# A change to a kernel

A Trainium2 kernel in raw Bass. Each change is traced through the code before it is run; then its result is given, and at the end why.

## The inputs

From the reference program:

~~~python
kernel_name = 'mk_flamingo_gated_d1_seqx_r4_7b7fe6'
~~~

The reference program's inputs, by name, type and shape:

~~~text
x: float32 [2, 1024, 256]
ctx_768: float32 [2, 154, 192]
g_xattn: float32 [1]
g_ffn: float32 [1]
L0_xattn_Wq: float32 [256, 1024]
L0_xattn_Wk: float32 [192, 1024]
L0_xattn_Wv: float32 [192, 1024]
L0_xattn_Wo: float32 [1024, 256]
L0_xattn_bo: float32 [256]
L0_ffn_ln_gamma: float32 [256]
L0_ffn_ln_beta: float32 [256]
L0_ffn_router_w: float32 [8, 256]
L0_ffn_gate_up_w: float32 [8, 1024, 256]
L0_ffn_down_w: float32 [8, 256, 512]
~~~

## The kernel

This version passes the check below. Parts that the changes do not touch are left out, as marked.

~~~python
from contextlib import ExitStack
import concourse.bass as bass
from concourse import mybir
ALU = mybir.AluOpType
ACT = mybir.ActivationFunctionType
F32 = mybir.dt.float32
F32R = mybir.dt.float32r
BF16 = mybir.dt.bfloat16
I32 = mybir.dt.int32
U32 = mybir.dt.uint32
U16 = mybir.dt.uint16
AX_X = mybir.AxisListType.X
# ... lines 13 to 16 left out
def at_least(eng, sem, value):
    if not isinstance(value, int) or value > 0:
        eng.wait_ge(sem, value)
def pick(buf, t):
    if isinstance(t, int):
        return buf[:, t, :]
    return buf[:, bass.ds(t, 1), :].rearrange("p a d -> p (a d)")
def pick_cols(buf, t, col, n):
    if isinstance(t, int):
        return buf[:, t, col:col + n]
    return buf[:, bass.ds(t, 1), col:col + n].rearrange("p a d -> p (a d)")
def gated_xattn_moe(nc, x, ctxT, g_x, g_f, Wq, Wk, Wv, Wo, bo, gamma, beta, rwT, guT, dnT, out):
# ... lines 29 to 43 left out
    TPI, GPI = 4, 2
    UPI = UPT * TPI
    NI = NT // TPI
# ... lines 47 to 72 left out
    with ExitStack() as ctx:
# ... lines 74 to 80 left out
        queue = nc.dram_tensor("expert_queue", [E * REG + P, RW], F32)
        s = {}
        for name in ("ones const ctx_in wv_in wq_in wo_in small_in tanh wq_hi wq_lo kp k_hi k_lo vp vdone "
                     "out0 out0_q xf xfT_ps logits lg_read lsh ex chosen pos_ps pos_read row_sb rows_q gated pads_q picked "
# ... lines 85 to 96 left out
        order = sb("order", [P, E], U16)
# ... lines 98 to 118 left out
        def expert_at(sp, rank):
            return sp.value_load(order[0:1, rank:rank + 1] if isinstance(rank, int) else order[0:1, bass.ds(rank, 1)], min_val=0, max_val=E - 1)
# ... lines 121 to 126 left out
        def load_rows(sp, i, p, free=True):
            j = RT * i + p
            r = sp.value_load(table[0:1, 1, bass.ds(j, 1)] if not isinstance(j, int) else table[0:1, 1, j:j + 1], min_val=0, max_val=DUMMY // P)
# ... lines 130 to 151 left out
        with ExitStack() as actx:
# ... lines 153 to 177 left out
            cnt1 = asb("cnt1", [P, E]); cnti = asb("cnti", [P, E], I32); tiles = asb("tiles", [P, E]); key = asb("key", [P, E])
# ... lines 179 to 186 left out
            before = asb("before", [P, P], BF16)
# ... lines 188 to 197 left out
            oT_hi = asb("oT_hi", [P, INNER // P, P], F32R)
            oT_lo = asb("oT_lo", [P, INNER // P, P], F32R)
            probs = [None] * 4
            probs[0] = asb("probs0", [P, PW])
            probs[3] = asb("probs3", [P, PW])
            asb("gap2", [P, GAPS[1]])
            k_hi = asb("k_hi", [P, B, H // 2, 2 * NKB], F32R)
            wq_hi = asb("wq_hi", [P, KD, INNER], F32R)
            rows = asb("rows", [P, 2, TPI, RW])
            zrow = asb("zrow", [P, RW])
            gamma_b = asb("gamma_b", [P, D]); beta_b = asb("beta_b", [P, D])
            psum_row = asb("psum_row", [P, 2, H])
            rsum = asb("rsum", [P, H // 2])
            nmax = asb("nmax", [P, 4, HQ])
            mv = asb("mv", [P, 2, 2, 2]); stat6 = asb("stat6", [P, 2, 2, 6])
            rstd = asb("rstd", [P, 2, 2]); vare = asb("vare", [P, 2, 2])
            asb("gap3", [P, GAPS[2]])
            vdiag[1] = asb("vdiag1", [P, H // HQ, VC])
            with ExitStack() as early:
                wk = early.enter_context(nc.sbuf_tensor("wk", [CK, 2, INNER], F32))
            q_hi[1] = asb("q_hi1", [P, H // 2, GT], F32R)
            xT_hi = asb("xT_hi", [P, KD, GT], F32R)
            xT_lo = asb("xT_lo", [P, KD, GT], F32R)
            wo_lo = asb("wo_lo", [P, INNER // P, D], F32R)
            pT = [asb(f"pT{n}", [P, NBLK, P]) for n in range(2)]
            for n in (1, 2):
                probs[n] = asb(f"probs{n}", [P, PW])
            bo_b = asb("bo_b", [P, D])
            asb("gap4", [P, GAPS[3]])
            with ExitStack() as early:
                wq_raw = early.enter_context(nc.sbuf_tensor("wq_raw", [P, KD, INNER], F32))
            q_lo[1] = asb("q_lo1", [P, H // 2, GT], F32R)
            q_lo[0] = asb("q_lo0", [P, H // 2, GT], F32R)
            wq_lo = asb("wq_lo", [P, KD, INNER], F32R)
            xn = asb("xn", [P, 2, D])
            block = actx.enter_context(nc.Block())
            WARMING = 34
            JOB_SLOT = {0: 0, 1: 1, 2: 2, 4: 3, 5: 4}
            JOB_BANK = [0, 1, 0, 0, 1]
            FIRST_BANK = [0, 1, 0, 1, 0]
            TURN, LOGIT, COUNT = 9, 10, 14
            def count_unit(i):
                return COUNT - 1 if isinstance(i, int) and i == NI - 1 else COUNT
            LG0 = 2 * P
            def tile_at(i, n):
                k, r = divmod(n, TPI)
                return (r // 2) * (SEQ // P) + 2 * (i + k) + r % 2
            def two_tiles(i, b):
                first = b * (SEQ // P) + 2 * (i - 1)
                return x1[:, first:first + 2, :] if isinstance(i, int) else x1[:, bass.ds(first, 2), :]
            zero_keys = ((slice(DH, P), slice(0, NKB)), (slice(0, DH), slice(NKB, 2 * NKB)))
            @block.sync
            def _(sp):
                for b in range(B):
                    sp.dma_start(ctx_pad[:, b, :, P:P + NKB], ctxT[b].rearrange("(c p) k -> p c k", p=CK)).then_inc(s["ctx_in"], 16)
                for m in range(2):
                    half = slice(m * INNER // 2, (m + 1) * INNER // 2)
                    sp.dma_start(wk[:, :, half], Wk.rearrange("(c p) n -> p c n", p=CK)[:, :, half]).then_inc(s["wk_in"][m], 16)
                for n in (0, 2, 1, 3):
                    sp.dma_start(x1[:, 4 * n:4 * n + 4, :], x.rearrange("b (t p) d -> p (b t) d", p=P)[:, 4 * n:4 * n + 4, :]).then_inc(s["x_in"][n], 16)
                    if n == 0:
                        sp.dma_start(wv[:, :, :], Wv.rearrange("(c p) n -> p c n", p=CK)).then_inc(s["wv_in"], 16)
                        sp.dma_start(wq_raw[:, :, :], Wq.rearrange("(c p) n -> p c n", p=P)).then_inc(s["wq_in"], 16)
                for dst, src in ((gx, g_x), (gf, g_f), (bo_b, bo), (gamma_b, gamma), (beta_b, beta)):
                    sp.dma_start(dst[:, :], src.partition_broadcast(P)).then_inc(s["small_in"], 16)
                sp.dma_start(rw[:, :, :], rwT.rearrange("(c p) e -> p c e", p=P)).then_inc(s["small_in"], 16)
                sp.dma_start(wo_raw[:, :, :], Wo.rearrange("(c p) n -> p c n", p=P)).then_inc(s["wo_in"], 16)
                sp.wait_ge(s["zero"], 1)
                sp.dma_start(queue[DUMMY:DUMMY + P, :], zrow[:, :]).then_inc(s["zero_q"], 16)
                sp.dma_start(out[N:N + P, :], zrow[:, 0:D]).then_inc(s["zero_q"], 16)
                def send_output(i):
                    sp.wait_ge(s["out0"], 2 * (i + 1))
                    for b in range(B):
                        dst = out[bass.ds((b * (SEQ // P) + 2 * i) * P, 2 * P), :].rearrange("(t p) d -> p t d", p=P)
                        sp.dma_start(dst, out0[:, 2 * b:2 * b + 2, :]).then_inc(s["out0_q"], 16)
                with sp.Fori(0, NI - 2) as i:
                    send_output(i)
                sp.wait_ge(s["lead"], 1)
                sp.wait_ge(s["scores"][1], UPI * (NI - 1) + 8)
                sp.wait_ge(s["proj"][4], GPI * NI)
                lead_expert = sp.value_load(lead_no[0:1, 0:1], min_val=0, max_val=E - 1)
                for n in range(3):
                    load_part(sp, 0, lead_expert, n)
                for p in range(2):
                    r = sp.value_load(lead_row[0:1, p:p + 1], min_val=0, max_val=DUMMY // P)
                    sp.dma_start(xq[p][:, :], queue[bass.ds(r * P, P), :]).then_inc(s["xq_in"][p], 16)
                send_output(NI - 2)
                def load_parts(parts):
                    for rank, n in parts:
                        load_part(sp, rank, expert_at(sp, rank), n)
                sp.wait_ge(s["order"], 1)
                sp.wait_ge(s["scores"][1], UPI * NI)
                load_parts([(1, n) for n in range(3)])
                sp.wait_ge(s["table_a"], 1)
                sp.wait_ge(s["rows_q"], 16 * 2 * (NT - TPI))
                for j in range(UNROLLED):
                    if j + 2 == NA:
                        sp.wait_ge(s["table"], 1)
                        sp.wait_ge(s["rows_q"], 16 * 2 * NT)
                        sp.wait_ge(s["pads_q"], 16 * E)
                        sp.wait_ge(s["zero_q"], 32)
                    load_rows(sp, *divmod(j + 2, RT))
                    if j == 0:
                        sp.wait_ge(s["pv"], UPI * NI)
                    if j == 3:
                        sp.wait_ge(s["y"], NT)
                    if j == COUNT_SLOT + 1:
                        sp.wait_ge(s["pads"], 1)
                        for e in range(E):
                            first = sp.value_load(pad[0:1, e:e + 1], min_val=0, max_val=DUMMY - P)
                            sp.dma_start(queue[bass.ds(first, P), :], zrow[:, :]).then_inc(s["pads_q"], 16)
                    if j == NA - 1:
                        send_output(NI - 1)
                    if j == NA + 1:
                        sp.wait_ge(s["out0_q"], 32 * NI)
                    load_parts(LOADS.get(j, ()))
                with sp.Fori(UNROLLED // RT, LOOPS) as i:
                    for p in range(RT):
                        load_rows(sp, i + (p + 2) // RT, (p + 2) % RT)
                for j in range(RT * LOOPS + 2, MT):
                    load_rows(sp, *divmod(j, RT))
            @block.gpsimd
            def _(pool):
                nc.gpsimd.memset(ones[:, :], 1.0).then_inc(s["ones"], 1)
                nc.gpsimd.memset(ctx_pad[:, :, :, 0:P], 0.0)
                nc.gpsimd.memset(ctx_pad[:, :, :, P + NKB:], 0.0).then_inc(s["const"], 1)
                nc.gpsimd.memset(ident[:, :], 0.0)
                nc.gpsimd.memset(before[:, :], 1.0)
                nc.gpsimd.memset(neg_half[:, :], -0.5)
                nc.gpsimd.memset(eps[:, :], LN_EPS)
                nc.gpsimd.memset(base_cnt[:, :], 0.0)
                nc.gpsimd.iota(token_no[:, :], [[P, NT]], base=0, channel_multiplier=1)
                nc.gpsimd.iota(tie_rank[:, :, :], [[0, TPI], [-1, E]], base=E, channel_multiplier=0, allow_small_or_imprecise_dtypes=True)
                nc.gpsimd.iota(region0[:, :, :], [[0, TPI], [REG, E]], base=0, channel_multiplier=0, allow_small_or_imprecise_dtypes=True)
                nc.gpsimd.drain()
                nc.gpsimd.affine_select(out=ident[:, :], in_=ident[:, :], compare_op=ALU.not_equal, fill=1.0,
                                        base=0, pattern=[[-1, P]], channel_multiplier=1)
                nc.gpsimd.affine_select(out=before[:, :], in_=before[:, :], compare_op=ALU.is_gt, fill=0.0,
                                        base=0, pattern=[[1, P]], channel_multiplier=-1).then_inc(s["const"], 1)
                nc.gpsimd.iota(slot_no[:, :], [[1, MT]], base=0, channel_multiplier=0, allow_small_or_imprecise_dtypes=True)
                nc.gpsimd.iota(expert_no[:, :], [[1, E]], base=0, channel_multiplier=0, allow_small_or_imprecise_dtypes=True)
                def rstd_step(i, par):
                    g = GPI * i + par
                    pool.wait_ge(s["xstat"], g + 1)
                    nc.gpsimd.tensor_tensor(vare[:, par, :], mv[:, par, :, 1], eps[:, 0:2], ALU.add)
                    nc.gpsimd.drain()
                    nc.gpsimd.tensor_tensor(rstd[:, par, :], vare[:, par, :], neg_half[:, 0:2], ALU.pow).then_inc(s["xrstd"], 1)
                nc.gpsimd.drain()
                for half, keys in zero_keys:
                    nc.gpsimd.memset(k_lo[half, :, :, keys].bitcast(F32), 0.0).then_inc(s["k_zero"], 1)
                    nc.gpsimd.drain()
                rstd_step(0, 0)
                rstd_step(0, 1)
                pool.wait_ge(s["tanh"], 1)
                nc.gpsimd.tensor_scalar(bo_b[:, :], bo_b[:, :], tgx[:, 0:1], None, ALU.mult)
                nc.gpsimd.drain()
                def add_bias(i, gl):
                    pool.wait_ge(s["xn"], GPI * i + gl + 1)
                    for j in range(2):
                        tile = pick(x1, tile_at(i, 2 * gl + j))
                        last = nc.gpsimd.tensor_tensor(tile, tile, bo_b[:, :], ALU.add)
                    last.then_inc(s["xres"], 1)
                add_bias(0, 0)
                add_bias(0, 1)
                pool.wait_ge(s["wo_in"], 16)
                for c in range(4):
                    part = slice(2 * c, 2 * c + 2)
                    nc.gpsimd.tensor_copy(wo_hi[:, part, :], wo_raw[:, part, :]).then_inc(s["wo_split"], 1)
                    pool.wait_ge(s["wo_split"], 2 * c + 1)
                    nc.gpsimd.tensor_tensor(wo_lo[:, part, :], wo_raw[:, part, :], wo_hi[:, part, :].bitcast(F32), ALU.subtract).then_inc(s["wo_split"], 1)
                def route_rstd(i, k, b):
                    two = slice(2 * b, 2 * b + 2)
                    pool.wait_ge(s[("stat1", "stat2")[k]][b], i)
                    nc.gpsimd.tensor_tensor(vare_b[:, k, two], mv_b[:, k, two, 1], eps[:, 0:2], ALU.add).then_inc(s["var"][2 * k + b], 1)
                    pool.wait_ge(s["var"][2 * k + b], i)
                    nc.gpsimd.tensor_tensor(rstd_b[:, k, two], vare_b[:, k, two], neg_half[:, 0:2], ALU.pow).then_inc(s["rstd"][2 * k + b], 1)
                def first_norm(i, b):
                    route_rstd(i, 0, b)
                    nc.gpsimd.drain()
                    two, shape = slice(2 * b, 2 * b + 2), [P, 2, D]
                    nc.gpsimd.tensor_tensor(xin[:, two, :], two_tiles(i, b), mv_b[:, 0, two, 0:1].to_broadcast(shape), ALU.subtract)
                    nc.gpsimd.drain()
                    nc.gpsimd.tensor_tensor(xin[:, two, :], xin[:, two, :], rstd_b[:, 0, two].unsqueeze(2).to_broadcast(shape), ALU.mult).then_inc(s["xin"][b], 1)
                def second_norm(i, b):
                    route_rstd(i, 1, b)
                    nc.gpsimd.drain()
                    for j in (2 * b, 2 * b + 1):
                        nc.gpsimd.tensor_scalar(xf[:, j, :], xin[:, j, :], mv_b[:, 1, j, 0:1], rstd_b[:, 1, j:j + 1], ALU.subtract, ALU.mult)
                    nc.gpsimd.drain()
                    two, shape = slice(2 * b, 2 * b + 2), [P, 2, D]
                    nc.gpsimd.tensor_tensor(xf[:, two, :], xf[:, two, :], gamma_b[:, :].unsqueeze(1).to_broadcast(shape), ALU.mult)
                    nc.gpsimd.drain()
                    nc.gpsimd.tensor_tensor(xf[:, two, :], xf[:, two, :], beta_b[:, :].unsqueeze(1).to_broadcast(shape), ALU.add).then_inc(s["xf"], 1)
                def number_tokens(i):
                    of_batch = token_no[:, :].rearrange("p (b t) -> p b t", b=B)
                    first = 2 * (i - 1)
                    of_batch = of_batch[:, :, first:first + 2] if isinstance(i, int) else of_batch[:, :, bass.ds(first, 2)]
                    for k in range(2):
                        last = nc.gpsimd.tensor_copy(rows[:, k, :, D:RW].bitcast(I32).rearrange("p (b t) o -> p b (t o)", b=B), of_batch)
                    last.then_inc(s["rows_made"], 1)
                def gated_rows(i):
                    pool.wait_ge(s["chosen"], i)
                    at_least(pool, s["rows_q"], 16 * 2 * TPI * (i - 1))
                    for k in range(2):
                        for j in range(TPI):
                            if k == 0 and j == 0:
                                nc.gpsimd.tensor_tensor(rows[:, 0, 0, 0:D], xf[:, 0, :], gate[:, 0, 0:1].to_broadcast([P, D]), ALU.mult)
                                continue
# ... lines 406 to 449 stand in the diff
                    pool.wait_ge(s["xq_in"][p % 2], 16 * ((RT // 2) * i + p // 2 + 1))
                    at_least(pool, s["e_idx"], j - 2 * RT + 1 if static else j - RT + 1)
                    nc.gpsimd.tensor_tensor(tok[j % (2 * RT) if static else p][:, :], xq[p % 2][:, D:RW].bitcast(U32), no_offset[:, :],
                                            ALU.add).then_inc(s["e_tok"], 1)
                def scatter_add(i, p):
                    j = RT * i + p
                    static = isinstance(j, int) and j < UNROLLED
                    pool.wait_ge(s["e_ysb"], j + 1)
                    pool.wait_ge(s["e_tok"], j + 1)
                    at_least(pool, s["e_add"], 16 * j)
                    nc.gpsimd.tensor_tensor(to_row[:, :], tok[j % (2 * RT) if static else p][:, :], no_offset[:, :], ALU.add).then_inc(s["e_idx"], 1)
                    nc.gpsimd.drain()
                    nc.gpsimd.indirect_dma_start(out[:, :], bass.IndirectOffsetOnAxis(to_row[:, 0:1], 0), yq[p][:, :], None,
                                                 compute_op=ALU.add).then_inc(s["e_add"], 16)
                pool.wait_ge(s["xq_in"][0], 16)
                nc.gpsimd.memset(no_offset[:, :], 0)
                nc.gpsimd.drain()
                tokens(0, 0)
                tokens(0, 1)
                pool.wait_ge(s["rows_q"], 16 * 2 * TPI * (NI - 2))
                number_tokens(NI - 1)
                nc.gpsimd.drain()
                route_rstd(NI, 0, 0)
                pool.wait_ge(s["gated"], 1)
                send_rows(NI - 1, 0)
                route_rstd(NI, 1, 0)
                pool.wait_ge(s["gated"], 2)
                send_rows(NI - 1, 1)
                split_low_pool(pool, 1, 0)
                split_low_pool(pool, 1, 1)
                pool.wait_ge(s["rows_q"], 16 * 2 * (NT - TPI))
                number_tokens(NI)
                nc.gpsimd.drain()
                route_rstd(NI, 0, 1)
                tokens(0, 2)
                route_rstd(NI, 1, 1)
                pool.wait_ge(s["out0_q"], 32 * (NI - 1))
                pool.wait_ge(s["zero_q"], 32)
                def slot(i, p):
                    if not (isinstance(i, int) and RT * i + p + 2 >= MT):
                        tokens(i + (p + 2) // RT, (p + 2) % RT)
                    scatter_add(i, p)
                scatter_add(0, 0)
                for j in range(1, COUNT_SLOT):
                    slot(*divmod(j, RT))
                pool.wait_ge(s["gated"], 3)
                tokens(*divmod(COUNT_SLOT + 2, RT))
                send_rows(NI, 0)
                tokens(*divmod(COUNT_SLOT + 3, RT))
                pool.wait_ge(s["gated"], 4)
                send_rows(NI, 1)
                scatter_add(*divmod(COUNT_SLOT, RT))
                tokens(*divmod(COUNT_SLOT + 4, RT))
                scatter_add(*divmod(COUNT_SLOT + 1, RT))
                tokens(*divmod(COUNT_SLOT + 5, RT))
                scatter_add(*divmod(COUNT_SLOT + 2, RT))
                scatter_add(*divmod(COUNT_SLOT + 3, RT))
                for j in range(COUNT_SLOT + 4, UNROLLED):
                    if j == NA:
                        pool.wait_ge(s["out0_q"], 32 * NI)
                    slot(*divmod(j, RT))
                with pool.Fori(UNROLLED // RT, LOOPS) as i:
                    for p in range(RT):
                        slot(i, p)
                for j in range(RT * LOOPS, MT):
                    slot(*divmod(j, RT))
                pool.wait_ge(s["e_add"], 16 * MT)
            @block.tensor
            def _(pe):
                pe.wait_ge(s["ones"], 1)
                for _ in range(WARMING):
                    nc.tensor.matmul(M_BANK[1][:, 0:P], ones[:, :], ones[:, :], start=True, stop=True)
                pe.wait_ge(s["ctx_in"], 32)
                for m in range(H // 2):
                    if m % 4 == 0:
                        pe.wait_ge(s["wk_in"][m // 4], 16)
                    if m >= 4:
                        pe.wait_ge(s["k_lo"], m - 3)
                    for c in range(2):
                        last = nc.tensor.matmul(bank[m % 4][:, 0:B * NKB].rearrange("p (b k) -> p b k", b=B),
# ... lines 530 to 532 left out
                def group_job(g, par, k, banks, free):
                    at = M_BANK[banks[k]]
                    free()
                    if k == 0:
                        pe.wait_ge(s["xn"], g + 1)
                        if isinstance(g, int) and g == 0:
# ... lines 539 to 610 left out
                def project_out(i, u):
                    for half in range(2):
                        pe.wait_ge(s["ot_sb"][half], TPI * i + u // UPT)
                    if isinstance(i, int) and TPI * i + u // UPT == 1:
# ... lines 615 to 658 left out
                def slot(i, u):
                    first = isinstance(i, int) and i == 0
                    last = isinstance(i, int) and i == NI - 1
# ... lines 662 to 730 left out
                with pe.Fori(1, NI - 1) as i:
# ... lines 732 to 740 left out
                def rank_of(i, p):
                    j = RT * i + p
                    if isinstance(j, int) and j < 2:
                        return 0
                    return pe.value_load(table[0:1, 0, bass.ds(j, 1)] if not isinstance(j, int) else table[0:1, 0, j:j + 1], min_val=0, max_val=E - 1)
                def weights(part, rank, col, n):
                    if isinstance(rank, int):
# ... lines 748 to 778 left out
                def expert_slot(i, p, more=True):
                    j = RT * i + p
                    static = isinstance(j, int)
# ... lines 782 to 801 left out
                    if more:
# ... lines 803 to 829 left out
                with pe.Fori(UNROLLED // RT, LOOPS) as i:
                    for p in range(RT):
                        expert_slot(i, p)
                for j in range(RT * LOOPS, MT):
                    expert_slot(*divmod(j, RT), more=(j < MT - 1))
# ... lines 835 to 838 left out
            def _(act):
# ... lines 840 to 876 left out
                def slot(i, u):
                    first = isinstance(i, int) and i == 0
                    last = isinstance(i, int) and i == NI - 1
# ... lines 880 to 907 left out
                with act.Fori(1, NI - 1) as i:
# ... lines 909 to 930 left out
                def gated(i, k):
                    act.wait_ge(s["picked"], 2 * (i - NI + 1) + k + 1)
                    act.wait_ge(s["rows_q"], 16 * 2 * TPI * (i - 1))
# ... lines 934 to 939 left out
                def expert_slot(i, p, more=True):
                    j = RT * i + p
                    static = isinstance(j, int)
# ... lines 943 to 949 left out
                    if more:
# ... lines 951 to 974 left out
                with act.Fori(UNROLLED // RT, LOOPS) as i:
                    for p in range(RT):
                        expert_slot(i, p)
                for j in range(RT * LOOPS, MT):
                    expert_slot(*divmod(j, RT), more=(j < MT - 1))
# ... lines 980 to 982 left out
            def _(dve):
# ... lines 984 to 1062 left out
                def first_norm(b):
                    dve.wait_ge(s["rstd"][b], NI)
                    for j in (2 * b, 2 * b + 1):
                        last = v.tensor_scalar(xin[:, j, :], pick(x1, tile_at(NI, j - TPI)), mv_b[:, 0, j, 0:1], rstd_b[:, 0, j:j + 1], ALU.subtract, ALU.mult)
                    last.then_inc(s["xin"][b], 1)
                    v.drain()
                def second_norm(b):
                    dve.wait_ge(s["rstd"][2 + b], NI)
                    dve.wait_ge(s["gated"], 2)
                    for j in (2 * b, 2 * b + 1):
                        v.scalar_tensor_tensor(xf[:, j, :], xin[:, j, :], mv_b[:, 1, j, 0:1], gamma_b[:, :], ALU.subtract, ALU.mult)
                    v.drain()
                    for j in (2 * b, 2 * b + 1):
                        last = v.scalar_tensor_tensor(xf[:, j, :], xf[:, j, :], rstd_b[:, 1, j:j + 1], beta_b[:, :], ALU.mult, ALU.add)
                    last.then_inc(s["xf"], 1)
# ... lines 1078 to 1099 left out
                def choose(i, k):
                    gates = v.tensor_reduce(gate[:, k, :], pr[k][:, :, :], AX_X, ALU.max)
                    if isinstance(i, int) and i >= NI - 1:
# ... lines 1103 to 1128 left out
                def route_step(i, u):
# ... lines 1130 to 1133 left out
                    if isinstance(i, int) and i == NI - 1:
# ... lines 1135 to 1144 left out
                def slot(i, u):
                    first = isinstance(i, int) and i == 0
                    last = isinstance(i, int) and i == NI - 1
# ... lines 1148 to 1227 left out
                with dve.Fori(1, NI - 1) as i:
# ... lines 1229 to 1249 left out
                    then(v.tensor_copy(order[:, :], order_f[:, :])).then_inc(s["order"], 1)
# ... lines 1251 to 1289 left out
                def count_tiles():
                    then(v.tensor_scalar(cnt1[:, :], base_cnt[:, :], float(P - 1), None, ALU.add))
                    tiles_of(cnt1, tiles, 1)
                    then(v.tensor_tensor(left[:, :], tiles[:, :], used[:, :], ALU.subtract))
# ... lines 1294 to 1311 left out
                def expert_slot(i, p, more=True):
                    j = RT * i + p
                    static = isinstance(j, int)
                    hidden_T(*((i - 1, RT - 1) if p == 0 else (i, p - 1)))
                    if static and j == 2:
                        second_norm(1)
# ... lines 1318 to 1324 left out
                    if more:
# ... lines 1326 to 1331 left out
                    if static and j == 1:
                        first_norm(1)
# ... lines 1334 to 1347 left out
                for u in range(UPI):
                    if u == 14:
                        rank_experts()
                        first_norm(0)
# ... lines 1352 to 1364 left out
                second_norm(0)
# ... lines 1366 to 1369 left out
                with dve.Fori(UNROLLED // RT, LOOPS) as i:
                    for p in range(RT):
                        expert_slot(i, p)
                for j in range(RT * LOOPS, MT):
                    expert_slot(*divmod(j, RT), more=(j < MT - 1))
# ... lines 1375 to 1398 left out
~~~

## The check

Each version is built for the chip and then run in the instruction-level simulator with its race detector on. The run must end, and the outputs must be finite and agree with the reference within bounds. A version can fail by a data race, a semaphore race, a deadlock, NaN or inf, wrong values, a read of memory that it has not written, or a refusal by the build. The simulator fills memory that was never written with NaN and refuses most reads of bytes that still belong to an earlier tile.

## Change 1, to the kernel above

~~~diff
--- before.py
+++ after.py
@@ -406,44 +406,46 @@
                             nc.gpsimd.tensor_scalar(rows[:, k, j, 0:D], xf[:, j, :], gate[:, k, j:j + 1], None, ALU.mult)
                     number_tokens(i)
                     nc.gpsimd.drain()
-                def send_rows(i, k):
-                    if k == 0:
+                def send_rows(i, k, tiles=range(TPI)):
+                    if k == 0 and 0 in tiles:
                         pool.wait_ge(s["row_sb"], i)
                         nc.gpsimd.tensor_tensor(row_at[:, :, :], row[:, :, :], no_shift[:, :].unsqueeze(2).to_broadcast([P, 2, TPI]), ALU.add)
                         nc.gpsimd.drain()
-                    for j in range(TPI):
+                    for j in tiles:
                         nc.gpsimd.indirect_dma_start(queue[:, :], bass.IndirectOffsetOnAxis(row_at[:, k, j:j + 1], 0),
                                                      rows[:, k, j, :], None).then_inc(s["rows_q"], 16)
-                def body(i, more=True):
-                    behind = not (isinstance(i, int) and i == 0)
-                    if behind:
-                        first_norm(i, 0)
+                def norms(i, more=True):
+                    sends = i > 1
+                    first_norm(i, 0)
+                    if sends:
+                        send_rows(i - 1, 0, (0, 1))
                     if more:
                         rstd_step(i + 1, 0)
-                    if behind:
-                        first_norm(i, 1)
-                        second_norm(i, 0)
-                        second_norm(i, 1)
-                    if more:
-                        add_bias(i + 1, 0)
-                        rstd_step(i + 1, 1)
-                        add_bias(i + 1, 1)
-                    if behind:
-                        gated_rows(i)
-                body(0)
+                    first_norm(i, 1)
+                    if sends:
+                        send_rows(i - 1, 0, (2, 3))
+                    second_norm(i, 0)
+                    if sends:
+                        send_rows(i - 1, 1, (0, 1))
+                    second_norm(i, 1)
+                    if sends:
+                        send_rows(i - 1, 1, (2, 3))
+                def next_group(i):
+                    add_bias(i + 1, 0)
+                    rstd_step(i + 1, 1)
+                    add_bias(i + 1, 1)
+                rstd_step(1, 0)
+                next_group(0)
                 pool.wait_ge(s["vdone"], B * len(pieces) // 2)
                 nc.gpsimd.drain()
                 nc.gpsimd.memset(zrow[:, 0:D], 0.0)
                 nc.gpsimd.memset(no_shift[:, :], 0)
                 nc.gpsimd.iota(zrow[:, D:RW].bitcast(I32), [[0, 1]], base=N, channel_multiplier=1).then_inc(s["zero"], 1)
-                with pool.Fori(1, NI - 1) as i:
-                    body(i)
-                    for k in range(2):
-                        send_rows(i, k)
-                first_norm(NI - 1, 0)
-                first_norm(NI - 1, 1)
-                second_norm(NI - 1, 0)
-                second_norm(NI - 1, 1)
+                for i in range(1, NI - 1):
+                    norms(i)
+                    next_group(i)
+                    gated_rows(i)
+                norms(NI - 1, more=False)
                 def tokens(i, p):
                     j = RT * i + p
                     static = isinstance(j, int) and j < UNROLLED
~~~

### Trace

1. The single hunk, all in the gpsimd block:
- `send_rows` gains `tiles`; the `row_sb` wait and the write of `row_at` run only for `k == 0 and 0 in tiles`. Touches `row`, `row_at`, `rows`, `queue`, `row_sb`, `rows_q`.
- `body` is split into `norms` and `next_group`. `norms(i)` now sends the rows of group i-1 in four pairs between the norm steps. Touches `xin`, `xf`, `rstd`, `xstat`, `stat1`, `stat2`.
- `body(0)` becomes `rstd_step(1, 0)` and `next_group(0)`.
- `pool.Fori(1, NI - 1)` becomes a Python loop, and the sends after `body(i)` are gone.
- The four norm calls for NI-1 become `norms(NI - 1, more=False)`, which carries the sends of group NI-2.

2. Sizes. `x1` is loaded in four parts of 4 tiles, so NT = 16, TPI = 4 and NI = 4. The loop runs i = 1, 2. Old Pool order per trip: norms(i), next group, `gated_rows(i)`, send(i). New order: norms(1) with no sends (`sends = i > 1`), `next_group(1)`, `gated_rows(1)`, norms(2) with send(1), `next_group(2)`, `gated_rows(2)`, norms(3) with send(2), then the unchanged tail.

3. Prologue. `body(0)` had `behind` false and `more` true, giving `rstd_step(1, 0)`, `add_bias(1, 0)`, `rstd_step(1, 1)`, `add_bias(1, 1)`. The new two lines issue the same four calls in the same order.

4. Removed waits. The old body held the waits inside `first_norm`, `second_norm`, `rstd_step`, `add_bias` and `gated_rows`; each of these calls survives with the same arguments. `rstd_step(i + 1, 0)` stays between the two `first_norm` calls, and is skipped for i = 3 as before. No `wait_ge` is lost; only `wait_ge(s["row_sb"], i)` moves.

5. Count of `rows_q`. Each group sends 2 × 4 DMAs at 16 each, 128 per group. Group 1 is sent in norms(2), group 2 in norms(3), groups 3 and 4 in the tail. The total is 512 = `16 * 2 * NT`, and `16 * 2 * (NT - TPI)` = 384 is still the end of group 3. `0 in tiles` holds only for `(0, 1)`, so `row_at` is written once per group; the tail's default `range(TPI)` contains 0.

6. Is `rows` overwritten while a send reads it? `gated_rows(2)` runs `at_least(pool, s["rows_q"], 128)`. At that point Pool has issued exactly the 8 DMAs of group 1, all inside norms(2), so 128 can only mean all have landed. In the tail, `wait_ge(s["rows_q"], 16 * 2 * TPI * (NI - 2))` = 256 follows norms(3), with 16 DMAs issued and group 3 not yet issued. ACT's `gated(3, k)` waits for 256 too, and group 3 is issued only after `wait_ge(s["gated"], 1)`. The Trainium skill's page "DMA: Bandwidth & Descriptors" warns that a shared semaphore can be filled by a later DMA in flight; these waits sit at totals of everything issued, so nothing later can fill them.

7. Are the rows complete before the send? `gated_rows(i)` ends with `nc.gpsimd.drain()` after `number_tokens(i)`, and the send of group i comes later on the same queue. That drain covers the read.

8. Is `row_at` overwritten while earlier DMAs still read it as offsets? The write for group 2 sits in norms(3), after `gated_rows(2)` waited for 128. The write for group 3, in `send_rows(NI - 1, 0)`, follows the wait for 256. Each write is followed by `drain()` before its first DMA. `no_shift` is set before the loop, and drains lie between that memset and its first read in norms(2).

9. The moved read of `row`. Pool reads `row` for group i-1 just after `first_norm(i, 0)`, behind `wait_ge(s["row_sb"], i - 1)`. When may `row` for group i be written? Routing of group i starts from `xf`, which `second_norm(i, 0)` signals on `s["xf"]`. That increment comes after the read and its `drain()` in Pool's queue. So any writer downstream of the group i logits is ordered after the read. For i = 3 the same holds: the read for group 2 precedes `second_norm(3, 0)`. The writer of `row` is in lines left out.

10. Can `wait_ge(s["row_sb"], 1)` be met by the second increment instead of the first? The second increment belongs to group 2 positions, which depend on `xf` of group 2, issued by Pool after this wait. Only the first increment can meet it; likewise value 2 in norms(3).

11. Deadlock. The wait for `row_sb` ≥ i-1 now stands after `first_norm(i, 0)` instead of before it, so it is later and blocks less: previously all of body(i) stood behind it. The new risk is the reverse, that something needed by `first_norm(i, 0)` waits on `rows_q` of group i-1. `first_norm(i, 0)` waits for `stat1[0]` ≥ i. The printed waiters on `rows_q` are: Pool (128, 256, 384), SP (384, 512, after `table_a`), and ACT `gated` (256, 384), which serves groups 3 and 4 after `picked`. `picked` for group 3 follows `xf` of group 3, issued after all sends of group 2. None of them precedes `stat1`. DVE and PE waits in the omitted lines cannot be checked.

12. SP's early read of `queue`. SP waits `s["lead"]`, `scores[1]` and `proj[4]`, then loads `queue[bass.ds(r * P, P), :]` into `xq[p]` with no `rows_q` wait of its own. Those rows are scattered by earlier groups, and group 2's scatter is now issued later, during norms(3), the last pair after `second_norm(3, 1)`. Does `lead` carry the order? Its increment is in the omitted DVE lines. Old code had no explicit Pool wait for 256 between send(2) and `first_norm(NI - 1, 0)` either, and likely completion could come only from an explicit `rows_q` wait, whose totals step 5 shows unchanged. Such a wait on DVE is met later now: 256 needs `second_norm(3, 1)`, which needs `stat2[1]` ≥ 3. A cycle would need that wait ahead of DVE's `stat2` for group 3; `rank_experts()` runs at u == 14, late in its slot loop, and the lines deciding this are left out.

13. Static indices. With i an int, `two_tiles`, `pick` and `number_tokens` take their `isinstance` branches: `first` = b·8 + 2(i-1), within 16 tiles; `of_batch[:, :, first:first + 2]` is 0:2 and 2:4. `at_least` skips value 0 at i = 1. `tile_at(3, 3)` = 8 + 6 + 1 = 15 is in range. No buffer, engine or operand type is new.

14. Weighing. Counts and the reuse of `rows` and `row_at` close on printed lines. The riskiest new access is the delayed read of `row` in `send_rows(i - 1, 0, (0, 1))`, closed by its `drain()` standing before the `s["xf"]` increments of group i. Open points are an unseen wait on `rows_q` ahead of the group 3 statistics (a deadlock) and the `lead` load of `queue` (a race); no printed line shows either. The forecast is that the version passes.

Verdict before the run: it passes the check (chance of passing: 77 in 100).

### Result

The version failed with a data race.

~~~text
RaceCondition: Single-core race (core 0)
READ(expert_queue) without proper synchronization with prior op WRITE(expert_queue) that updates s_rows_q to 208, but this READ only waited on s_rows_q >= 160. Both are SDMA packets (numbered per (queue, engine) ring, over the whole run, in the order their producers registered them): prior is packet #12 on SWDGE queue 0 (qPoolDynamic) engine 0; current is packets on HWDGE queue of SP (qSPDynamicHW) engines 0,1,2,3,4,5,6,7,8,9,10,11,12,13,14,15 (#27 on engine 0): different DMA queues, and nothing but a waited semaphore orders packets across queues. Remedy: wait the earlier DMA's semaphore befor [cut]
Prior Instruction I-1459 :  PL DMACopy out=[dt.float32@expert_queue_set:[[257, 17536], [1, 257]]] in=[dt.float32@rows_set+1028:[[2056, 128], [1, 257]], dt.uint32@row_at_set+4:[[8, 128], [1, 1]], R[Pool_last_index_1457]] queue=qPoolDynamic mode=Copy oob_is_err=True cce_op=AluOpType.bypass single_packet=False ant_dge_precooked=False  update:S[s_rows_q]+=16
Current Instruction I-160 :  SP DMACopy out=[dt.float32@xq1_set:[[257, 128], [1, 257]], R64[SP_bcreg0_lo:SP_bcreg0_hi]] in=[dt.float32@expert_queue_set:R[SP_tmp_158][[257, 128], [1, 257]], R64[SP_bcreg0_lo:SP_bcreg0_hi]] queue=qSPDynamicHW mode=Copy oob_is_err=True cce_op=AluOpType.bypass single_packet=False ant_dge_precooked=True  update:S[s_xq_in1]+=16
~~~

## Trying a fix

Step 12 names this read: SP's lead load of `queue` into `xq[1]`. The unordered write, raising `rows_q` to 208, is group 2's `k == 1`, `j == 0` send, now in `norms(3)`; the read covers only 160. SP itself must wait for 256, the end of group 2.

~~~diff
--- before.py
+++ after.py
@@ -279,4 +279,5 @@
                 for n in range(3):
                     load_part(sp, 0, lead_expert, n)
+                sp.wait_ge(s["rows_q"], 16 * 2 * TPI * (NI - 2))
                 for p in range(2):
                     r = sp.value_load(lead_row[0:1, p:p + 1], min_val=0, max_val=DUMMY // P)
~~~

The total of groups 1 and 2 is 256, and Pool issues group 3 only after its own wait for 256, so SP's wait covers every earlier scatter for both lead loads. The new risk is a deadlock: SP now stands behind `norms(3)` before `send_output(NI - 2)`. The printed part of `norms(3)` needs neither that output nor `xq`, but left-out DVE and PE lines may. Chance of passing: 80 in 100.

The patched version passed the check.

The run confirms that a wait for 256 in SP, ahead of both lead loads, closes the race and that its place causes no deadlock; a chip run was not made. It does not show which signal brought the 160. The patch cures the fault and keeps the spread sends. It gives up the overlap of those loads, and of `send_output(NI - 2)` behind them, with group 2's last scatters. "SP itself must wait" is too strong: a wait for 256 by an engine that SP waits for would also order the loads.

## Why change 1 failed

The rule is that of the Trainium skill's page "DMA: Bandwidth & Descriptors": a DMA that reads what another DMA wrote must be issued after the write is known to have landed, as by a wait on the writer's completion semaphore.

Before the change all of group 2 was issued ahead of `first_norm(NI - 1, 0)`, and that order passed. Issue order alone does not show that the writes had landed; the lines around `lead` that may have carried the order are left out. The 160 in the message is what Pool has issued before `first_norm(NI - 1, 1)` in the new order: group 1 and two scatters of group 2. By that page a chip could load stale rows too (not run).

The trace in hindsight. Step 12 reached the pair and let it go: "completion could come only from an explicit `rows_q` wait, whose totals step 5 shows unchanged". The totals are indeed unchanged, but the step took them, and what the old code did, as grounds that nothing was lost. The message refutes that conclusion, and leaves the "only" without support: it shows 160, and no printed `rows_q` wait is for 160.

The printed code showed that SP's later `load_rows` calls follow waits for 384 and 512 while the lead load has none, and that the change moved all eight scatters of group 2 to points after `first_norm(NI - 1, 0)`. No printed line closed that pair.

Step 14 then named the delayed read of `row` as the riskiest access and left the unclosed race as an open point. Step 11 is also wrong that `xf` of group 3 is "issued after all sends of group 2": the last pair, `send_rows(i - 1, 1, (2, 3))`, follows `second_norm(3, 1)` and its `xf` increment, as step 12 itself says. The counts in steps 5, 6 and 13 recount correctly. The deadlock raised in steps 11 and 12 does not occur in the patched version, which keeps the same Pool order.

To carry over. When a change issues DMA writes to a DRAM buffer later, list every DMA that reads the written bytes, from the same queue or another, and find the wait on the writers' completion semaphore at the full count. A reader with no such wait, either its own or one made by an engine whose signal it waits for, is to be treated as an open race until what orders it is found, even if the earlier order passed.
